# A change to a kernel

A Trainium2 kernel in raw Bass. Each change is traced through the code before it is run; then its result is given, and at the end why.

## The inputs

From the reference program:

~~~python
kernel_name = 'mk_vit_tower_d1_tok_img256_r4_a9f777'
~~~

The reference program's inputs, by name, type and shape:

~~~text
x: float32 [16, 1, 128, 512]
L0_tok_W: float32 [64, 64]
L0_tok_b: float32 [64]
L0_tok_pos_embed: float32 [1, 1024, 64]
L0_attn_kln_weight: float32 [8, 1, 8]
L0_attn_kln_bias: float32 [8, 1, 8]
L0_attn_vln_weight: float32 [8, 1, 8]
L0_attn_vln_bias: float32 [8, 1, 8]
L0_ffn_gate_w: float32 [64, 16]
L0_ffn_gate_b: float32 [16]
L0_ffn_w1: float32 [16, 64, 128]
L0_ffn_b1: float32 [16, 128]
L0_ffn_w2: float32 [16, 128, 64]
L0_ffn_b2: float32 [16, 64]
L0_ffn_gamma: float32 [64]
L0_ffn_beta: float32 [64]
~~~

## The kernel

This version passes the check below. Parts that the changes do not touch are left out, as marked.

~~~python
from contextlib import ExitStack
import concourse.bass as bass
from concourse import mybir
F32 = mybir.dt.float32
U32 = mybir.dt.uint32
ALU = mybir.AluOpType
ACT = mybir.ActivationFunctionType
AX_X = mybir.AxisListType.X
P = 128
B = 16
N = 1024
T = N // P
C = 64
# ... lines 14 to 16 left out
NE = 16
FH = 128
UN = P // NE
CHUNKS = FH // UN
W = 512
TILES = N // W
TT = W // P
# ... lines 24 to 30 stand in the diff
POOL_SLOTS = (1, 3, 5)
def on_pool(g):
    return g % BURST in POOL_SLOTS
def pool_gated(g):
    return g // BURST * len(POOL_SLOTS) + sum(x <= g % BURST for x in POOL_SLOTS)
def dve_gated(g):
    return g + 1 - pool_gated(g)
def has(batch):
    return 0 <= batch < B
def tower(nc, patches, tok_w, pos, vectors, kv_weight, kv_bias, per_row, w1, w2, b2, fixed, out):
    with ExitStack() as ctx:
        def sb(name, shape, dt=F32):
            return ctx.enter_context(nc.sbuf_tensor(name, shape, dt))
        def sem(name):
            return ctx.enter_context(nc.semaphore(name))
        fixed_sb = sb("fixed_sb", [P, 2 * P + NE + T])
        eye = fixed_sb[:, 0:P]
# ... lines 48 to 51 left out
        posb = sb("posb", [P, T * C])
# ... lines 53 to 58 left out
        kaug = kvaug[:, 0:2 * C]
        vaug = kvaug[:, 2 * C:3 * C]
# ... lines 61 to 63 left out
        w1f = sb("w1f", [P, CHUNKS * P])
# ... lines 65 to 67 left out
        nb1 = sb("nb1", [P, CHUNKS])
# ... lines 69 to 79 left out
        xin = [sb(f"xin{i}", [P, W]) for i in range(2)]
        h = [sb(f"h{i}", [P, T * C]) for i in range(2)]
        rstd1 = [sb(f"rstd1{i}", [P, T]) for i in range(2)]
# ... lines 83 to 95 left out
        naug = sb("naug", [P, T, C + 1])
        hcen = sb("hcen", [P, T * C])
        ht = sb("ht", [P, W])
        maug = sb("maug", [C + 1, C + 1])
        tm = sb("tm", [C + 1, C])
        am0 = sb("am0", [P, 2 * C])
        am = sb("am", [P, 2 * C])
        osc = sb("osc", [P, T * C])
# ... lines 104 to 110 left out
        xn = [sb(f"xn{i}", [P, T * C]) for i in range(3)]
        hb = [sb(f"hb{i}", [P, T * C]) for i in range(4)]
        xs = [sb(f"xs{i}", [P, W]) for i in range(2)]
        logit = sb("logit", [P, T * NE])
# ... lines 115 to 125 left out
        gat2 = sb("gat2", [P, T * NE])
        gates = sb("gates", [P, T * NE])
        spread = sb("spread", [P, N])
        gt = [sb(f"gt{i}", [P, N]) for i in range(2)]
        rl = [sb(f"rl{i}", [P, W]) for i in range(RRING)]
        hg = [sb(f"hg{i}", [P, W]) for i in range(GRING)]
        yt = sb("yt", [P, W])
        yc = sb("yc", [P, T * C])
        sq3 = sb("sq3", [P, T * C])
        ss3 = sb("ss3", [P, T])
        std3 = sb("std3", [P, T])
        rstd3 = sb("rstd3", [P, T])
# ... lines 138 to 147 stand in the diff
            sem(x) for x in ("pos_ready", "kv_weights", "ones_ready", "zero_ready"))
        nb1_ready, means_ready, centred, products_ready, bias_summed, out_weights = (
# ... lines 150 to 152 left out
        embedded, h_ready, sums_ready, hmean_ready, mean1_ready = (
            sem(x) for x in ("embedded", "h_ready", "sums_ready", "hmean_ready", "mean1_ready"))
# ... lines 155 to 159 left out
        ht_turned, ht_copied = sem("ht_turned"), sem("ht_copied")
        m_done, m_copied, t_done, t_copied, kv_done, am0_ready, am_ready = (
            sem(x) for x in ("m_done", "m_copied", "t_done", "t_copied", "kv_done", "am0_ready",
                             "am_ready"))
        attended, osc_ready, h2_ready, halves_ready, stats_ready = (
            sem(x) for x in ("attended", "osc_ready", "h2_ready", "halves_ready", "stats_ready"))
        std2_ready, nmean2_ready, rstd2_ready, shift2_ready, xn_ready, hb_ready = (
            sem(x) for x in ("std2_ready", "nmean2_ready", "rstd2_ready", "shift2_ready", "xn_ready",
                             "hb_ready"))
        x_turned, xs_ready = sem("x_turned"), sem("xs_ready")
        logits_done, logit_ready, top_ready, topi_ready, topf_ready, gap_ready, egap_ready = (
            sem(x) for x in ("logits_done", "logit_ready", "top_ready", "topi_ready", "topf_ready",
# ... lines 172 to 176 left out
        g_turned, g_copied = sem("g_turned"), sem("g_copied")
        s_done, relu_done = sem("s_done"), sem("relu_done")
        gated_dve, gated_pool = sem("gated_dve"), sem("gated_pool")
        y_pairs, y_copied, f_done = (sem(x) for x in ("y_pairs", "y_copied", "f_done"))
        yc_ready, ss3_ready, std3_ready = (sem(x) for x in ("yc_ready", "ss3_ready", "std3_ready"))
        rstd3_ready, yn_ready, yg_ready, res_ready = (
            sem(x) for x in ("rstd3_ready", "yn_ready", "yg_ready", "res_ready"))
# ... lines 184 to 189 stand in the diff
            return buf[:, :].rearrange("p (t c) -> p t c", t=T)
        def block_of(t):
# ... lines 192 to 194 left out
        def per_block(small, n=C):
            return small[:, :].unsqueeze(2).to_broadcast([P, T, n])
        def per_head(small):
            return small[:, :].unsqueeze(2).to_broadcast([P, GROUPS, HD])
        def over_blocks(row, n=C):
            return row[:, :].unsqueeze(1).to_broadcast([P, T, n])
# ... lines 201 to 205 left out
        def _(sp):
            sp.dma_start(posb[:, :], pos[:, :]).then_inc(pos_in, 16)
            def load_later_constants():
# ... lines 209 to 211 left out
                for row in range(2):
                    half = slice(row * C, (row + 1) * C)
# ... lines 214 to 235 left out
        def _(pool):
# ... lines 237 to 239 left out
            nc.gpsimd.memset(naug[:, :, C:C + 1], 1.0).then_inc(ones_ready, 1)
            nc.gpsimd.memset(epsc[:, :], EPS).then_inc(ones_ready, 1)
# ... lines 242 to 246 left out
            def center_tokens(k, par):
                pool.wait_ge(mean1_ready, k + 1)
                wait(pool, ht_turned, k)
                wait(pool, sqt_ready, k)
                nc.gpsimd.tensor_tensor(blocks(hcen), blocks(h[par]), per_block(nmean1),
                                        ALU.add).then_inc(hcen_ready, 1)
# ... lines 253 to 258 stand in the diff
                wait(pool, wt2_ready, k)
                nc.gpsimd.tensor_tensor(egap[:, :], euler[:, :], gap[:, :], ALU.pow).then_inc(egap_ready, 1)
            def gate_sum(k):
                pool.wait_ge(egap_ready, k + 1)
                wait(pool, wt1_ready, k)
                nc.gpsimd.tensor_tensor(gden[:, :], egap[:, :], one8[:, :], ALU.add).then_inc(gden_ready, 1)
            def experts(buf):
                return buf[:, :].rearrange("p (t e) -> p t e", e=NE)
# ... lines 267 to 278 left out
            def shift_again(k):
                pool.wait_ge(rstd2_ready, k + 1)
                pool.wait_ge(nmean2_ready, k + 1)
                wait(pool, xn_ready, k)
                nc.gpsimd.tensor_tensor(shift2[:, :], nmean2[:, :], rstd2[:, :],
                                        ALU.mult).then_inc(shift2_ready, 1)
# ... lines 285 to 289 left out
            def times_gamma(k):
                pool.wait_ge(yn_ready, k + 1)
                wait(pool, res_ready, k)
                nc.gpsimd.tensor_tensor(blocks(yg), blocks(yn), over_blocks(gam),
                                        ALU.mult).then_inc(yg_ready, 1)
            def add_residual(k):
                pool.wait_ge(yg_ready, k + 1)
                wait(pool, stored, 16 * k)
                nc.gpsimd.tensor_tensor(res[:, :], yg[:, :], hb[k % 4][:, :], ALU.add).then_inc(res_ready, 1)
            def gate_chunk(s, par, q):
                g = STEP * s + q
                n = pool_gated(g)
                pool.wait_ge(relu_done, n)
                wait(pool, y_pairs, (g - GRING) // 2 + 1)
# ... lines 304 to 333 stand in the diff
        @block.scalar
        def _(act):
            act.dma_start(vectors_sb[:, :], vectors.unsqueeze(0).to_broadcast([P, 3 * C + NE])).then_inc(pos_in, 16)
            act.dma_start(fixed_sb[:, :], fixed[:, :]).then_inc(embed_in, 16)
            act.wait_ge(ones_ready, 2)
            nc.scalar.activation(warm[:, :], epsc[:, :], ACT.Sqrt)
            def square_heads(k):
                act.wait_ge(hc_ready, k + 1)
                wait(act, hss_ready, k)
                nc.scalar.activation(sq1[:, :], hc[:, :], ACT.Square).then_inc(sq1_ready, 1)
            def square_tokens(k):
                act.wait_ge(hcen_ready, k + 1)
                wait(act, ss1_ready, k)
                nc.scalar.activation(sqt[:, :], hcen[:, :], ACT.Square).then_inc(sqt_ready, 1)
            def roots(k):
                act.wait_ge(ss1_ready, k + 1)
                wait(act, rstd1_ready, k)
                wait(act, den_ready, k)
                nc.scalar.activation(std1[:, :], ss1[:, :], ACT.Sqrt, bias=epsc[:, 0:1],
                                     scale=1.0 / C).then_inc(std1_ready, 1)
                act.wait_ge(hss_ready, k + 1)
                nc.scalar.activation(hstd[:, :], hss[:, :], ACT.Sqrt,
                                     scale=1.0 / (HD - 1)).then_inc(hstd_ready, 1)
# ... lines 357 to 366 stand in the diff
                wait(act, shift2_ready, k)
                nc.scalar.activation(std2[:, :], stats2[:, :, 1], ACT.Sqrt,
                                     bias=epsc[:, 0:1]).then_inc(std2_ready, 1)
                nc.scalar.activation(nmean2[:, :], stats2[:, :, 0], ACT.Copy,
                                     scale=-1.0).then_inc(nmean2_ready, 1)
            def normalise_again(k):
                act.wait_ge(shift2_ready, k + 1)
                wait(act, yc_ready, k - 2)
                wait(act, x_turned, k - 2)
                for t in range(T):
                    last = nc.scalar.activation(xn[k % 3][:, block_of(t)], h2[:, block_of(t)], ACT.Identity,
                                                bias=shift2[:, t:t + 1], scale=rstd2[:, t:t + 1])
                last.then_inc(xn_ready, 1)
# ... lines 380 to 386 stand in the diff
                nc.scalar.activation(spread[:, :].rearrange("p (g u) -> p g u", u=UN),
                                     gates[:, :].unsqueeze(2).to_broadcast([P, T * NE, UN]),
                                     ACT.Copy).then_inc(spread_ready, 1)
# ... lines 390 to 396 stand in the diff
                wait(act, f_done, k)
                nc.scalar.activation(yt[:, :], py[:, :], ACT.Copy).then_inc(y_copied, 1)
            def square_last(k):
                act.wait_ge(yc_ready, k + 1)
                for t in range(T):
                    last = nc.scalar.activation(sq3[:, block_of(t)], yc[:, block_of(t)], ACT.Square,
                                                accum_out=ss3[:, t:t + 1])
                last.then_inc(ss3_ready, 1)
# ... lines 405 to 409 left out
            def scale_last(k):
                act.wait_ge(rstd3_ready, k + 1)
                wait(act, yg_ready, k)
                for t in range(T):
                    last = nc.scalar.activation(yn[:, block_of(t)], yc[:, block_of(t)], ACT.Copy,
                                                scale=rstd3[:, t:t + 1])
                last.then_inc(yn_ready, 1)
            def relu(s, q):
                g = STEP * s + q
                n = pool_gated(g)
# ... lines 420 to 460 stand in the diff
            dve.wait_ge(pos_in, 2 * 16)
            nc.vector.tensor_tensor(blocks(posb), blocks(posb), over_blocks(tokb),
                                    ALU.add).then_inc(pos_ready, 1)
            dve.wait_ge(pos_ready, 1)
            def kv_diagonals():
                dve.wait_ge(embed_in, 3 * 16)
                nc.vector.tensor_scalar(kaug[0:C, :].rearrange("p (n c) -> p n c", n=2),
                                        eye[0:C, 0:C].unsqueeze(1).to_broadcast([C, 2, C]), kwv[:, 0:1],
                                        None, ALU.mult).then_inc(kv_weights, 1)
                nc.vector.tensor_scalar(vaug[0:C, :], eye[0:C, 0:C], kwv[:, 1:2], None,
                                        ALU.mult).then_inc(kv_weights, 1)
# ... lines 472 to 478 stand in the diff
            def token_sums(k):
                dve.wait_ge(sums_ready, k + 1)
                nc.vector.tensor_reduce(sum1[:, :], hsum[:, :].rearrange("p (t g) -> p t g", g=HEADS),
                                        AX_X, ALU.add).then_inc(sum1_ready, 1)
# ... lines 483 to 493 left out
            def head_squares(k):
                dve.wait_ge(sq1_ready, k + 1)
                wait(dve, hstd_ready, k)
                nc.vector.tensor_reduce(hss[:, :], heads(sq1), AX_X, ALU.add).then_inc(hss_ready, 1)
            def token_squares(k):
                dve.wait_ge(sqt_ready, k + 1)
                wait(dve, std1_ready, k)
                nc.vector.tensor_reduce(ss1[:, :], blocks(sqt), AX_X, ALU.add).then_inc(ss1_ready, 1)
            def groups(buf):
                return buf[:, :].rearrange("p (t g) -> p t g", g=HEADS)
            def token_scale(k, par):
                dve.wait_ge(std1_ready, k + 1)
                nc.vector.reciprocal(rstd1[par][:, :], std1[:, :]).then_inc(rstd1_ready, 1)
            def head_denominators(k):
                dve.wait_ge(std1_ready, k + 1)
                dve.wait_ge(hstd_ready, k + 1)
                nc.vector.scalar_tensor_tensor(groups(den), per_block(std1, HEADS), EPS, groups(hstd),
                                               ALU.mult, ALU.add).then_inc(den_ready, 1)
            def invert_heads(k):
                dve.wait_ge(den_ready, k + 1)
                nc.vector.reciprocal(rden[:, :], den[:, :]).then_inc(rden_ready, 1)
            def normalise_heads(k):
                dve.wait_ge(rden_ready, k + 1)
                wait(dve, m_done, k)
                nc.vector.tensor_tensor(
                    naug[:, :, 0:C].rearrange("p t (g d) -> p t g d", d=HD),
                    hc[:, :].rearrange("p (t g d) -> p t g d", g=HEADS, d=HD),
                    rden[:, :].rearrange("p (t g) -> p t g", g=HEADS).unsqueeze(3)
# ... lines 522 to 532 stand in the diff
                dve.wait_ge(am0_ready, k + 1)
                wait(dve, attended, k)
                nc.vector.tensor_tensor(am[:, :], am0[:, :], eye[:, :], ALU.add).then_inc(am_ready, 1)
# ... lines 536 to 542 stand in the diff
                    dve.wait_ge(h2_ready, k + 1)
                for t in range(half * TT, half * TT + TT):
                    last = nc.vector.bn_stats(halves[:, t, :], h2[:, t * C:(t + 1) * C])
                last.then_inc(halves_ready, 1)
            def aggregate(k):
# ... lines 548 to 550 left out
                for t in range(T):
                    last = nc.vector.bn_aggr(stats2[:, t, :], halves[:, t, :])
                last.then_inc(stats_ready, 1)
            def scale_again(k):
                dve.wait_ge(std2_ready, k + 1)
                wait(dve, xn_ready, k)
                nc.vector.reciprocal(rstd2[:, :], std2[:, :]).then_inc(rstd2_ready, 1)
            def experts(buf):
# ... lines 559 to 565 stand in the diff
                for t in range(T):
                    last = nc.vector.max(top[:, t, :], logit[:, t * NE:(t + 1) * NE])
                last.then_inc(top_ready, 1)
            def top_gap(k):
                dve.wait_ge(top_ready, k + 1)
                wait(dve, egap_ready, k)
                nc.vector.tensor_tensor(gap[:, :], top[:, :, 1], top[:, :, 0],
                                        ALU.subtract).then_inc(gap_ready, 1)
            def top_places(k):
                dve.wait_ge(top_ready, k + 1)
                for t in range(T):
                    last = nc.vector.max_index(topi[:, t, :], top[:, t, :], logit[:, t * NE:(t + 1) * NE])
                last.then_inc(topi_ready, 1)
            def places_as_floats(k):
                dve.wait_ge(topi_ready, k + 1)
                nc.vector.tensor_copy(topf[:, :, :], topi[:, :, 0:2]).then_inc(topf_ready, 1)
            def mark_experts(k):
                dve.wait_ge(topf_ready, k + 1)
                wait(dve, gates_ready, k)
                for hit, n in ((hit1, 0), (hit2, 1)):
                    last = nc.vector.tensor_tensor(
                        hit[:, :].rearrange("p (t e) -> p t e", e=NE), over_blocks(expert_no, NE),
                        topf[:, :, n:n + 1].to_broadcast([P, T, NE]), ALU.is_equal)
                last.then_inc(hits_ready, 1)
            def first_weight(k):
                dve.wait_ge(gden_ready, k + 1)
                wait(dve, gats_ready, 2 * k)
                nc.vector.reciprocal(wt1[:, :], gden[:, :]).then_inc(wt1_ready, 1)
            def gate_chunk(s, par, q):
                g = STEP * s + q
                c = q // TILES
                dve.wait_ge(s_done, g + 1)
                wait(dve, y_pairs, (g - GRING) // 2 + 1)
# ... lines 599 to 605 stand in the diff
                return buf[:, :].rearrange("p (n c) -> p n c", c=C)
            def centre_out_weights():
                dve.wait_ge(ffn_in, 5 * 16)
                dve.wait_ge(b2_in, 16)
                nc.vector.tensor_reduce(w2m[:, :], by_chunk(w2f), AX_X, ALU.add)
                nc.vector.tensor_reduce(b2m[:, :], b2f[:, :], AX_X, ALU.add).then_inc(means_ready, 1)
                nc.vector.tensor_scalar(nb1[:, :], b1s[:, :], -1.0, None, ALU.mult).then_inc(nb1_ready, 1)
                dve.wait_ge(means_ready, 1)
                nc.vector.scalar_tensor_tensor(by_chunk(w2s), w2m[:, :].unsqueeze(2).to_broadcast([P, CHUNKS, C]),
                                               -1.0 / C, by_chunk(w2f), ALU.mult, ALU.add).then_inc(centred, 1)
                nc.vector.scalar_tensor_tensor(b2c[:, :], b2m[:, :].to_broadcast([P, C]), -1.0 / C, b2f[:, :],
                                               ALU.mult, ALU.add).then_inc(centred, 1)
            def out_bias():
                dve.wait_ge(centred, 2)
                nc.vector.tensor_tensor(by_chunk(wb), by_chunk(w2s),
                                        b1s[:, :].unsqueeze(2).to_broadcast([P, CHUNKS, C]),
                                        ALU.mult).then_inc(products_ready, 1)
                dve.wait_ge(products_ready, 1)
                nc.vector.tensor_reduce(wbs[:, :], wb[:, :].rearrange("p (n c) -> p c n", c=C), AX_X,
                                        ALU.add).then_inc(bias_summed, 1)
                nc.vector.tensor_reduce(wbt[:, :], wb[:, :].rearrange("p (r m c) -> p c r m", r=ROUNDS, c=C)
                                        [:, :, :, BURST // TILES - 1], AX_X, ALU.add).then_inc(bias_summed, 1)
                dve.wait_ge(bias_summed, 2)
                nc.vector.tensor_tensor(b2x[:, :], wbs[:, :], b2c[:, :], ALU.add).then_inc(out_weights, 1)
                nc.vector.tensor_tensor(b2y[:, :], wbt[:, :], b2c[:, :], ALU.add).then_inc(out_weights, 1)
            def add_ffn(k):
# ... lines 632 to 775 stand in the diff
                pe.wait_ge(gated_dve, dve_gated(g + 1))
                pe.wait_ge(gated_pool, pool_gated(g + 1))
                if c == 0:
                    wait(pe, y_copied, s)
                for tile in range(TILES):
                    last = nc.tensor.matmul(py[tile * C:(tile + 1) * C, :], w2s[:, c * C:(c + 1) * C],
                                            hg[(g + tile) % GRING][:, :], start=c == 0, stop=c == CHUNKS - 1,
                                            skip_group_check=True)
                if c == 0:
                    if s == 0:
                        pe.wait_ge(out_weights, 2)
                    for tile in range(TILES):
                        last = nc.tensor.matmul(py[tile * C:(tile + 1) * C, :], (b2x, b2y)[tile][:, :],
                                                gt[par][:, tile * W:(tile + 1) * W], start=False, stop=False,
                                                skip_group_check=True)
# ... lines 791 to 799 stand in the diff
                    hidden(s, par, q)
            def second_layer(s, par, r):
# ... lines 802 to 841 stand in the diff
           L0_ffn_w2, L0_ffn_b2, L0_ffn_gamma, L0_ffn_beta):
# ... lines 843 to 845 left out
    patches = np.asarray(x).reshape(B, 16, 8, 64, 8).transpose(0, 2, 4, 1, 3).reshape(B, C, P, TT, 2)
    w1 = np.asarray(L0_ffn_w1).reshape(NE, C, CHUNKS, UN).transpose(1, 2, 0, 3).reshape(C, CHUNKS * P)
    w2 = np.asarray(L0_ffn_w2).reshape(NE, CHUNKS, UN, C).transpose(0, 2, 1, 3).reshape(P, CHUNKS * C)
    b1 = np.asarray(L0_ffn_b1).reshape(NE, CHUNKS, UN).transpose(0, 2, 1).reshape(P, CHUNKS)
# ... lines 850 to 882 left out
~~~

## The check

Each version is built for the chip and then run in the instruction-level simulator with its race detector on. The run must end, and the outputs must be finite and agree with the reference within bounds. A version can fail by a data race, a semaphore race, a deadlock, NaN or inf, wrong values, a read of memory that it has not written, or a refusal by the build. The simulator fills memory that was never written with NaN and refuses most reads of bytes that still belong to an earlier tile.

## Change 1, to the kernel above

~~~diff
--- before.py
+++ after.py
@@ -24,7 +24,7 @@
 STEP = CHUNKS * TILES
 ROUNDS = 4
 BURST = STEP // ROUNDS
-SRING = 5
+BANKS = BURST - 1
 GRING = 2 * BURST
 RRING = 4
 EPS = 1e-5
@@ -138,10 +138,8 @@
         yn = sb("yn", [P, T * C])
         yg = sb("yg", [P, T * C])
         res = sb("res", [P, T * C])
-        ps = [ctx.enter_context(nc.psum_tensor(f"ps{i}", [P, W], F32)) for i in range(SRING)]
+        ps = [ctx.enter_context(nc.psum_tensor(f"ps{i}", [P, W], F32)) for i in range(BANKS)]
         py = ctx.enter_context(nc.psum_tensor("py", [P, W], F32))
-        pa = ctx.enter_context(nc.psum_tensor("pa", [P, W], F32))
-        pm = ctx.enter_context(nc.psum_tensor("pm", [P, W], F32))
         pos_in, embed_in, ffn_in = sem("pos_in"), sem("embed_in"), sem("ffn_in")
         sparse_in, b2_in = sem("sparse_in"), sem("b2_in")
         pos_ready, kv_weights, ones_ready, zero_ready = (
@@ -184,6 +182,8 @@
         def wait(eng, s, value):
             if value > 0:
                 eng.wait_ge(s, value)
+        def bank_of(g):
+            return g % BURST % BANKS
         def tile_of(q):
             return slice(q % TILES * W, (q % TILES + 1) * W)
         def blocks(buf):
@@ -253,6 +253,7 @@
             def add_attention(k, par):
                 pool.wait_ge(osc_ready, k + 1)
                 wait(pool, hb_ready, k)
+                wait(pool, xn_ready, k)
                 nc.gpsimd.tensor_tensor(h2[:, :], osc[:, :], h[par][:, :], ALU.add).then_inc(h2_ready, 1)
             def exp_gap(k):
                 pool.wait_ge(gap_ready, k + 1)
@@ -304,30 +305,26 @@
                 pool.wait_ge(g_copied, 2 * s + 2)
                 nc.gpsimd.tensor_tensor(hg[g % GRING][:, :], rl[n % RRING][:, :], gt[par][:, tile_of(q)],
                                         ALU.mult).then_inc(gated_pool, 1)
-            def gate_burst(s, par, r):
-                for n in POOL_SLOTS:
-                    gate_chunk(s, par, r * BURST + n)
-                    if r == 3 and n == POOL_SLOTS[0] and has(s + 2):
-                        shift_again(s + 2)
             def step(s, par):
                 for r in range(ROUNDS):
                     if has(s):
-                        gate_burst(s, par, r)
-                    elif r == 3 and has(s + 2):
-                        shift_again(s + 2)
-                    if r == 0 and has(s - 3):
-                        add_residual(s - 3)
+                        for n in POOL_SLOTS:
+                            gate_chunk(s, par, r * BURST + n)
+                    if r == 0 and has(s + 3):
+                        center_tokens(s + 3, 1 - par)
                     if r == 0 and has(s + 1):
                         add_beta(s + 1)
+                    if r == 1 and has(s + 2):
+                        add_attention(s + 2, par)
                     if r == 1 and has(s + 1):
                         exp_gap(s + 1)
                         gate_sum(s + 1)
-                    if r == 2 and has(s + 2):
-                        add_attention(s + 2, par)
+                    if r == 2 and has(s - 3):
+                        add_residual(s - 3)
                     if r == 2 and has(s + 1):
                         weigh_experts(s + 1)
-                    if r == 3 and has(s + 3):
-                        center_tokens(s + 3, 1 - par)
+                    if r == 3 and has(s + 2):
+                        shift_again(s + 2)
                     if r == 3 and has(s - 2):
                         times_gamma(s - 2)
             pipeline(pool, step)
@@ -357,10 +354,10 @@
             def copy_ht(k):
                 act.wait_ge(ht_turned, k + 1)
                 wait(act, attended, k)
-                nc.scalar.activation(ht[:, :], pm[:, :], ACT.Copy).then_inc(ht_copied, 1)
+                nc.scalar.activation(ht[:, :], ps[1][:, :], ACT.Copy).then_inc(ht_copied, 1)
             def copy_t(k):
                 act.wait_ge(t_done, k + 1)
-                nc.scalar.activation(tm[:, :], pa[0:C + 1, 128:128 + C], ACT.Copy).then_inc(t_copied, 1)
+                nc.scalar.activation(tm[:, :], ps[3][0:C + 1, 0:C], ACT.Copy).then_inc(t_copied, 1)
             def root_again(k):
                 act.wait_ge(stats_ready, k + 1)
                 wait(act, rstd2_ready, k)
@@ -380,7 +377,7 @@
             def copy_x(k, par):
                 act.wait_ge(x_turned, k + 1)
                 wait(act, s_done, STEP * (k - 1))
-                nc.scalar.activation(xs[par][:, :], pm[:, :], ACT.Copy).then_inc(xs_ready, 1)
+                nc.scalar.activation(xs[par][:, :], ps[1][:, :], ACT.Copy).then_inc(xs_ready, 1)
             def spread_gates(k):
                 act.wait_ge(gates_ready, k + 1)
                 wait(act, g_turned, 2 * k)
@@ -390,7 +387,7 @@
             def copy_gates(k, par, half):
                 act.wait_ge(g_turned, 2 * k + half + 1)
                 wait(act, y_pairs, CHUNKS * (k - 1))
-                nc.scalar.activation(gt[par][:, half * W:(half + 1) * W], (pm, pa)[half][:, :],
+                nc.scalar.activation(gt[par][:, half * W:(half + 1) * W], ps[1 + half][:, :],
                                      ACT.Copy).then_inc(g_copied, 1)
             def copy_y(k):
                 act.wait_ge(y_pairs, CHUNKS * (k + 1))
@@ -420,41 +417,41 @@
                 c = q // TILES
                 act.wait_ge(s_done, g + 1)
                 wait(act, gated_pool, n - RRING)
-                nc.scalar.activation(rl[n % RRING][:, :], ps[g % SRING][:, :], ACT.Relu,
+                nc.scalar.activation(rl[n % RRING][:, :], ps[bank_of(g)][:, :], ACT.Relu,
                                      bias=b1s[:, c:c + 1]).then_inc(relu_done, 1)
             def relu_burst(s, r):
                 for n in POOL_SLOTS:
                     relu(s, r * BURST + n)
             def step(s, par):
                 for r in range(ROUNDS):
-                    if r == 3 and has(s + 2):
-                        root_again(s + 2)
                     if has(s):
                         relu_burst(s, r)
                     if r == 0 and has(s + 2):
-                        roots(s + 2)
+                        copy_t(s + 2)
                     if r == 0 and has(s + 1):
                         copy_x(s + 1, 1 - par)
+                    if r == 0 and has(s + 3):
+                        square_heads(s + 3)
                     if r == 0 and has(s - 1):
                         copy_y(s - 1)
-                    if r == 1 and has(s + 2):
-                        copy_t(s + 2)
-                        copy_ht(s + 2)
+                    if r == 0 and has(s + 3):
+                        square_tokens(s + 3)
                     if r == 1 and has(s - 2):
                         square_last(s - 2)
                         root_last(s - 2)
                         scale_last(s - 2)
+                    if r == 1 and has(s + 3):
+                        roots(s + 3)
                     if r == 2 and has(s + 3):
-                        square_heads(s + 3)
+                        copy_ht(s + 3)
                     if r == 2 and has(s + 1):
                         spread_gates(s + 1)
-                    if r == 3 and has(s + 2):
-                        normalise_again(s + 2)
                     if r == 3 and has(s + 1):
                         copy_gates(s + 1, 1 - par, 0)
                         copy_gates(s + 1, 1 - par, 1)
-                    if r == 3 and has(s + 3):
-                        square_tokens(s + 3)
+                    if r == 3 and has(s + 2):
+                        root_again(s + 2)
+                        normalise_again(s + 2)
             pipeline(act, step)
         @block.vector
         def _(dve):
@@ -472,7 +469,7 @@
             def add_position(k, par):
                 dve.wait_ge(embedded, k + 1)
                 wait(dve, h2_ready, k - 1)
-                nc.vector.tensor_tensor(h[par][:, :], pm[:, :], posb[:, :], ALU.add).then_inc(h_ready, 1)
+                nc.vector.tensor_tensor(h[par][:, :], ps[2][:, :], posb[:, :], ALU.add).then_inc(h_ready, 1)
             def head_sums(k, par):
                 dve.wait_ge(h_ready, k + 1)
                 nc.vector.tensor_reduce(hsum[:, :], heads(h[par]), AX_X, ALU.add).then_inc(sums_ready, 1)
@@ -522,11 +519,11 @@
                     .to_broadcast([P, T, HEADS, HD]), ALU.mult).then_inc(n_ready, 1)
             def copy_m(k):
                 dve.wait_ge(m_done, k + 1)
-                nc.vector.tensor_copy(maug[:, :], pa[0:C + 1, 0:C + 1]).then_inc(m_copied, 1)
+                nc.vector.tensor_copy(maug[:, :], ps[3][0:C + 1, 0:C + 1]).then_inc(m_copied, 1)
             def attention_matrix(k):
                 dve.wait_ge(kv_done, k + 1)
                 nc.vector.tensor_tensor(am0[:, :].rearrange("p (n c) -> p n c", n=2),
-                                        pa[:, 256:256 + C].unsqueeze(1).to_broadcast([P, 2, C]),
+                                        ps[4][:, 0:C].unsqueeze(1).to_broadcast([P, 2, C]),
                                         mask_n[:, :].rearrange("p (n c) -> p n c", n=2),
                                         ALU.mult).then_inc(am0_ready, 1)
             def add_identity(k):
@@ -536,7 +533,7 @@
             def scale_attention(k, par):
                 dve.wait_ge(attended, k + 1)
                 wait(dve, h2_ready, k)
-                nc.vector.tensor_tensor(blocks(osc), blocks(pa), per_block(rstd1[par]),
+                nc.vector.tensor_tensor(blocks(osc), blocks(ps[2]), per_block(rstd1[par]),
                                         ALU.mult).then_inc(osc_ready, 1)
             def statistics(k, half):
                 if half == 0:
@@ -559,7 +556,7 @@
                 return buf[:, :].rearrange("p (t e) -> p t e", e=NE)
             def add_gate_bias(k):
                 dve.wait_ge(logits_done, k + 1)
-                nc.vector.tensor_tensor(experts(logit), pm[:, 0:T * NE].rearrange("p (t e) -> p t e", e=NE),
+                nc.vector.tensor_tensor(experts(logit), ps[1][:, 0:T * NE].rearrange("p (t e) -> p t e", e=NE),
                                         over_blocks(gbias, NE), ALU.add).then_inc(logit_ready, 1)
             def top_values(k):
                 dve.wait_ge(logit_ready, k + 1)
@@ -599,7 +596,7 @@
                 dve.wait_ge(g_copied, 2 * s + q % TILES + 1)
                 if s == 0 and q == 0:
                     dve.wait_ge(nb1_ready, 1)
-                nc.vector.scalar_tensor_tensor(hg[g % GRING][:, :], ps[g % SRING][:, :], nb1[:, c:c + 1],
+                nc.vector.scalar_tensor_tensor(hg[g % GRING][:, :], ps[bank_of(g)][:, :], nb1[:, c:c + 1],
                                                gt[par][:, tile_of(q)], ALU.max,
                                                ALU.mult).then_inc(gated_dve, 1)
             def by_chunk(buf):
@@ -632,144 +629,186 @@
                 dve.wait_ge(f_done, k + 1)
                 dve.wait_ge(xn_ready, k + 1)
                 wait(dve, yn_ready, k)
-                nc.vector.tensor_tensor(yc[:, :], pm[:, :], xn[k % 3][:, :], ALU.add).then_inc(yc_ready, 1)
+                nc.vector.tensor_tensor(yc[:, :], ps[4][:, :], xn[k % 3][:, :], ALU.add).then_inc(yc_ready, 1)
             def invert_last(k):
                 dve.wait_ge(std3_ready, k + 1)
                 nc.vector.reciprocal(rstd3[:, :], std3[:, :]).then_inc(rstd3_ready, 1)
-            def gate_burst(s, par, r):
-                for n in range(BURST):
-                    if n not in POOL_SLOTS:
-                        gate_chunk(s, par, r * BURST + n)
-                    if r == 3 and n == 2 and has(s + 2):
-                        scale_again(s + 2)
             def step(s, par):
                 for r in range(ROUNDS):
-                    if r == 1 and has(s + 2):
-                        copy_m(s + 2)
-                    if r == 1 and has(s + 1):
-                        add_gate_bias(s + 1)
-                    if r == 2 and has(s + 2):
+                    if has(s):
+                        for n in range(BURST):
+                            if n not in POOL_SLOTS:
+                                gate_chunk(s, par, r * BURST + n)
+                    if r == 0 and has(s + 2):
                         attention_matrix(s + 2)
                         add_identity(s + 2)
-                    if r == 2 and has(s + 3):
+                    if r == 0 and has(s + 3):
                         add_position(s + 3, 1 - par)
-                    if r == 3 and has(s - 1):
-                        add_ffn(s - 1)
-                    if has(s):
-                        gate_burst(s, par, r)
-                    elif r == 3 and has(s + 2):
-                        scale_again(s + 2)
-                    if r == 0 and has(s + 2):
-                        token_scale(s + 2, par)
-                        head_denominators(s + 2)
-                        invert_heads(s + 2)
-                        normalise_heads(s + 2)
-                    if r == 0 and s == -2:
-                        kv_diagonals()
-                    if r == 1 and has(s + 1):
-                        top_values(s + 1)
-                        top_gap(s + 1)
-                        top_places(s + 1)
-                        places_as_floats(s + 1)
-                        mark_experts(s + 1)
-                    if r == 1 and has(s - 2):
-                        invert_last(s - 2)
-                    if r == 1 and s == -1:
-                        out_bias()
-                    if r == 2 and has(s + 2):
-                        scale_attention(s + 2, par)
-                    if r == 2 and has(s + 1):
-                        first_weight(s + 1)
-                    if r == 2 and has(s + 3):
                         head_sums(s + 3, 1 - par)
                         token_sums(s + 3)
                         token_mean(s + 3)
                         center_heads(s + 3, 1 - par)
-                    if r == 2 and s == -2:
-                        centre_out_weights()
-                    if r == 2 and has(s + 2):
+                    if r == 1 and has(s + 1):
+                        add_gate_bias(s + 1)
+                    if r == 1 and has(s + 2):
+                        scale_attention(s + 2, par)
+                    if r == 1 and has(s - 2):
+                        invert_last(s - 2)
+                    if r == 1 and has(s + 1):
+                        top_values(s + 1)
+                        top_gap(s + 1)
+                    if r == 1 and has(s + 3):
+                        head_squares(s + 3)
+                        token_squares(s + 3)
+                    if r == 1 and s == -1:
+                        out_bias()
+                    if r == 2 and has(s + 1):
+                        top_places(s + 1)
+                        places_as_floats(s + 1)
+                        mark_experts(s + 1)
+                        first_weight(s + 1)
+                    if r == 2 and has(s + 3):
+                        token_scale(s + 3, 1 - par)
+                        head_denominators(s + 3)
+                        invert_heads(s + 3)
+                        normalise_heads(s + 3)
+                    if r == 2 and s == -3:
+                        kv_diagonals()
+                    if r == 3 and has(s + 2):
                         statistics(s + 2, 0)
                         statistics(s + 2, 1)
                         aggregate(s + 2)
                     if r == 3 and has(s + 3):
-                        head_squares(s + 3)
-                        token_squares(s + 3)
+                        copy_m(s + 3)
+                    if r == 3 and has(s - 1):
+                        add_ffn(s - 1)
+                    if r == 3 and has(s + 2):
+                        scale_again(s + 2)
+                    if r == 3 and s == -3:
+                        centre_out_weights()
             pipeline(dve, step)
         @block.tensor
         def _(pe):
             pe.wait_ge(sparse_in, 2 * 16)
+            def slot_read(g):
+                if on_pool(g):
+                    pe.wait_ge(relu_done, pool_gated(g))
+                else:
+                    pe.wait_ge(gated_dve, dve_gated(g))
+            def bank_after_slot(s, r, n):
+                if has(s):
+                    slot_read(STEP * s + r * BURST + n)
             def embed_patches(k, par):
                 pe.wait_ge(loaded, 16 * (k + 1))
-                wait(pe, ht_copied, k)
+                bank_after_slot(k - 3, 0, 2)
+                wait(pe, g_copied, 2 * k - 4)
                 for j in range(TT):
-                    last = nc.tensor.matmul(pm[:, j * P:(j + 1) * P], xin[par][:, j * P:(j + 1) * P],
+                    last = nc.tensor.matmul(ps[2][:, j * P:(j + 1) * P], xin[par][:, j * P:(j + 1) * P],
                                             wt[:, :], start=True, stop=True)
                 last.then_inc(embedded, 1)
             def turn_tokens(k):
+                if k == 0:
+                    pe.wait_ge(embed_in, 3 * 16)
                 pe.wait_ge(hcen_ready, k + 1)
-                pe.wait_ge(h_ready, k + 1)
-                wait(pe, logit_ready, k)
+                bank_after_slot(k - 3, 2, 1)
+                wait(pe, logit_ready, k - 1)
                 for j in range(TT):
-                    last = nc.tensor.transpose(pm[:, j * P:(j + 1) * P], hcen[:, j * P:(j + 1) * P], eye[:, :])
+                    last = nc.tensor.transpose(ps[1][:, j * P:(j + 1) * P], hcen[:, j * P:(j + 1) * P], eye[:, :])
                 last.then_inc(ht_turned, 1)
             def gram(k):
+                if k == 0:
+                    pe.wait_ge(ones_ready, 2)
                 pe.wait_ge(n_ready, k + 1)
-                wait(pe, g_copied, 2 * k - 2)
+                bank_after_slot(k - 3, 3, 3)
+                wait(pe, t_copied, k)
                 for t in range(T):
-                    last = nc.tensor.matmul(pa[0:C + 1, 0:C + 1], naug[:, t, :], naug[:, t, :],
+                    last = nc.tensor.matmul(ps[3][0:C + 1, 0:C + 1], naug[:, t, :], naug[:, t, :],
                                             start=(t == 0), stop=(t == T - 1))
                 last.then_inc(m_done, 1)
             def times_v(k):
+                if k == 0:
+                    pe.wait_ge(kv_weights, 2)
                 pe.wait_ge(m_copied, k + 1)
-                nc.tensor.matmul(pa[0:C + 1, 128:128 + C], maug[:, :], vaug[:, :], start=True,
+                bank_after_slot(k - 2, 0, 3)
+                nc.tensor.matmul(ps[3][0:C + 1, 0:C], maug[:, :], vaug[:, :], start=True,
                                  stop=True).then_inc(t_done, 1)
             def times_k(k):
                 pe.wait_ge(t_copied, k + 1)
-                nc.tensor.matmul(pa[:, 256:256 + C], kaug[:, :], tm[:, :], start=True,
+                bank_after_slot(k - 2, 0, 4)
+                wait(pe, yc_ready, k - 3)
+                nc.tensor.matmul(ps[4][:, 0:C], kaug[:, :], tm[:, :], start=True,
                                  stop=True).then_inc(kv_done, 1)
             def attention(k):
                 pe.wait_ge(am_ready, k + 1)
                 pe.wait_ge(ht_copied, k + 1)
+                bank_after_slot(k - 2, 1, 2)
+                pe.wait_ge(h_ready, min(k + 2, B))
                 for j in range(TT):
-                    last = nc.tensor.matmul(pa[:, j * P:(j + 1) * P], ht[:, j * P:(j + 1) * P], am[:, :],
+                    last = nc.tensor.matmul(ps[2][:, j * P:(j + 1) * P], ht[:, j * P:(j + 1) * P], am[:, :],
                                             start=True, stop=True)
                 last.then_inc(attended, 1)
             def turn_x(k):
                 pe.wait_ge(xn_ready, k + 1)
-                pe.wait_ge(h_ready, min(k + 2, B))
-                wait(pe, g_copied, 2 * k)
+                bank_after_slot(k - 1, 0, 1)
+                wait(pe, g_copied, 2 * k - 1)
                 for j in range(TT):
-                    last = nc.tensor.transpose(pm[:, j * P:(j + 1) * P], xn[k % 3][:, j * P:(j + 1) * P], eye[:, :])
+                    last = nc.tensor.transpose(ps[1][:, j * P:(j + 1) * P], xn[k % 3][:, j * P:(j + 1) * P], eye[:, :])
                 last.then_inc(x_turned, 1)
             def gate_logits(k, par):
+                if k == 0:
+                    pe.wait_ge(ffn_in, 5 * 16)
                 pe.wait_ge(xs_ready, k + 1)
+                bank_after_slot(k - 1, 1, 1)
                 for j in range(TT):
-                    last = nc.tensor.matmul(pm[:, 2 * j * NE:2 * (j + 1) * NE], xs[par][:, j * P:(j + 1) * P],
+                    last = nc.tensor.matmul(ps[1][:, 2 * j * NE:2 * (j + 1) * NE], xs[par][:, j * P:(j + 1) * P],
                                             gw2[:, :], start=True, stop=True)
                 last.then_inc(logits_done, 1)
             def turn_gates(k, half):
                 pe.wait_ge(spread_ready, k + 1)
+                bank_after_slot(k - 1, 3, 1 + half)
                 if half == 0:
-                    pe.wait_ge(h_ready, min(k + 3, B))
-                    wait(pe, yc_ready, k - 1)
+                    pe.wait_ge(ht_copied, min(k + 3, B))
                 else:
                     pe.wait_ge(osc_ready, min(k + 2, B))
                 for j in range(TT):
                     b = 2 * j + half
-                    last = nc.tensor.transpose((pm, pa)[half][:, j * P:(j + 1) * P],
+                    last = nc.tensor.transpose(ps[1 + half][:, j * P:(j + 1) * P],
                                                spread[:, b * P:(b + 1) * P], eye[:, :])
                 last.then_inc(g_turned, 1)
+            def small_read(s, r, n):
+                if (r, n) in ((0, 1), (0, 2)):
+                    pe.wait_ge(g_copied, 2 * s + n)
+                if (r, n) == (0, 3):
+                    pe.wait_ge(m_copied, min(s + 3, B))
+                if (r, n) == (0, 4):
+                    wait(pe, yc_ready, s - 1)
+                if (r, n) == (1, 1):
+                    pe.wait_ge(xs_ready, min(s + 2, B))
+                if (r, n) == (1, 2):
+                    pe.wait_ge(h_ready, min(s + 4, B))
+                if (r, n) == (1, 3):
+                    pe.wait_ge(t_copied, min(s + 3, B))
+                if (r, n) == (1, 4):
+                    pe.wait_ge(am0_ready, min(s + 3, B))
+                if (r, n) == (2, 1):
+                    pe.wait_ge(logit_ready, min(s + 2, B))
+                if (r, n) == (2, 2):
+                    pe.wait_ge(osc_ready, min(s + 3, B))
+                if (r, n) == (3, 1):
+                    pe.wait_ge(ht_copied, min(s + 4, B))
             def hidden(s, par, q):
                 g = STEP * s + q
+                r, n = divmod(q, BURST)
                 c = q // TILES
-                if g >= SRING and on_pool(g - SRING):
-                    pe.wait_ge(relu_done, pool_gated(g - SRING))
-                elif g >= SRING:
-                    pe.wait_ge(gated_dve, dve_gated(g - SRING))
+                if n == BURST - 1:
+                    slot_read(g - n)
+                elif g >= BURST:
+                    slot_read(g - 1 if n == 0 else g - BURST)
+                small_read(s, r, n)
                 if q == 0:
                     pe.wait_ge(xs_ready, s + 1)
                 rows = slice(q % TILES * C, (q % TILES + 1) * C)
-                nc.tensor.matmul(ps[g % SRING][:, :], w1f[rows, c * P:(c + 1) * P], xs[par][rows, :],
+                nc.tensor.matmul(ps[bank_of(g)][:, :], w1f[rows, c * P:(c + 1) * P], xs[par][rows, :],
                                  start=True, stop=True).then_inc(s_done, 1)
             def combine(s, par, c):
                 g = STEP * s + TILES * c
@@ -791,9 +830,10 @@
                 last.then_inc(y_pairs, 1)
             def tokens_again(k):
                 pe.wait_ge(y_copied, k + 1)
-                pe.wait_ge(h_ready, min(k + 5, B))
+                bank_after_slot(k + 1, 3, 4)
+                pe.wait_ge(am0_ready, min(k + 4, B))
                 for j in range(TT):
-                    last = nc.tensor.transpose(pm[:, j * P:(j + 1) * P], yt[:, j * P:(j + 1) * P], eye[:, :])
+                    last = nc.tensor.transpose(ps[4][:, j * P:(j + 1) * P], yt[:, j * P:(j + 1) * P], eye[:, :])
                 last.then_inc(f_done, 1)
             def first_layer(s, par, r):
                 for q in range(r * BURST, (r + 1) * BURST):
@@ -802,40 +842,34 @@
                 for c in range(r * BURST // TILES, (r + 1) * BURST // TILES):
                     combine(s, par, c)
             def step(s, par):
-                if s == -2:
-                    pe.wait_ge(embed_in, 3 * 16)
-                    pe.wait_ge(ones_ready, 2)
                 for r in range(ROUNDS):
                     if has(s):
                         first_layer(s, par, r)
+                    if r == 0 and has(s + 2):
+                        times_v(s + 2)
+                    if r == 0 and has(s + 3):
+                        embed_patches(s + 3, 1 - par)
+                    if r == 0 and has(s + 2):
+                        times_k(s + 2)
                     if r == 0 and has(s + 1):
                         turn_x(s + 1)
+                    if r == 1 and has(s + 1):
+                        gate_logits(s + 1, 1 - par)
                     if r == 1 and has(s + 2):
-                        turn_tokens(s + 2)
-                        times_v(s + 2)
-                    if r == 2 and has(s - 1):
-                        tokens_again(s - 1)
-                    if r == 2 and has(s + 2):
                         attention(s + 2)
+                    if r == 2 and has(s + 3):
+                        turn_tokens(s + 3)
                     if r == 3 and has(s + 1):
                         turn_gates(s + 1, 0)
                         turn_gates(s + 1, 1)
+                    if r == 3 and has(s + 3):
+                        gram(s + 3)
+                    if r == 3 and has(s - 1):
+                        tokens_again(s - 1)
                     if r == 0 and has(s - 1):
                         second_layer(s - 1, 1 - par, ROUNDS - 1)
                     elif has(s) and r > 0:
                         second_layer(s, par, r - 1)
-                    if r == 0 and s == -1:
-                        pe.wait_ge(ffn_in, 5 * 16)
-                    if r == 0 and has(s + 1):
-                        gate_logits(s + 1, 1 - par)
-                    if r == 0 and has(s + 2):
-                        gram(s + 2)
-                    if r == 0 and s == -2:
-                        pe.wait_ge(kv_weights, 2)
-                    if r == 1 and has(s + 2):
-                        times_k(s + 2)
-                    if r == 1 and has(s + 3):
-                        embed_patches(s + 3, 1 - par)
             pipeline(pe, step)
 def kernel(x, L0_tok_W, L0_tok_b, L0_tok_pos_embed, L0_attn_kln_weight, L0_attn_kln_bias,
            L0_attn_vln_weight, L0_attn_vln_bias, L0_ffn_gate_w, L0_ffn_gate_b, L0_ffn_w1, L0_ffn_b1,
~~~

### Trace

**Step 1, hunks in order.**
- `SRING` goes and `BANKS = BURST - 1` comes.
- PSUM: `ps` grows to BANKS tensors, `py` stays, and `pa` and `pm` go.
- `bank_of(g)` is new.
- Pool: `add_attention` gains a wait on `xn_ready`, and `step` is reordered.
- ACT: `copy_ht`, `copy_t`, `copy_x`, `copy_gates` and `relu` read `ps` banks, and `step` is reordered.
- DVE: `add_position`, `copy_m`, `attention_matrix`, `scale_attention`, `add_gate_bias`, `gate_chunk` and `add_ffn` read `ps` banks. The gates now come first in each round, and `add_ffn` comes after them.
- PE: `slot_read`, `bank_after_slot` and `small_read` are new, all small matmuls move to banks 1 to 4, and `step` is reordered.

**Step 2, sizes.** CHUNKS = 16, TILES = 2, STEP = 32, BURST = 8, BANKS = 7, GRING = 16. Each [128, 512] F32 tensor is 2 KiB per partition, so 7 + 1 fills exactly the 8 banks. Slots 0 to 6 map to banks 0 to 6, and slot 7 maps to bank 0. Widths of 65, 64 and 128 columns fit. Each operand is read by ACT or DVE and none by Pool, so access is legal. DVE takes one PSUM input in each changed instruction.

**Step 3, slot reuse.** In `hidden`, n = 7 does `slot_read(g - n)`, the slot 0 reader. n = 0 waits for `g - 1`, slot 7 of the previous burst. The others wait for `g - 8`. For g = 7, dve_gated(0) = 1. For g = 8, dve_gated(7) = 8 - 3 = 5, and the DVE slots 0, 2, 4, 6, 7 number five. For g = 9, relu_done ≥ pool_gated(1) = 1. The counts agree.

**Step 4, small results against the next slot, middle step s = 5.**
- (0,1) and (0,2) need turn_gates(5): g_copied 11 and 12.
- (0,3) needs gram(7): m_copied 8.
- (0,4) needs tokens_again(3): yc_ready 4.
- (1,1) needs turn_x(6): xs_ready 7.
- (1,2) needs embed_patches(8): h_ready 9.
- (1,3) and (1,4) need times_v(7) and times_k(7): counts of 8.
- (2,1) needs gate_logits(6): logit_ready 7.
- (2,2) needs attention(7): osc_ready 8.
- (3,1) needs turn_tokens(8): ht_copied 9.

All match the lines of `small_read`. They run only inside `hidden`, so only where `has(s)` holds.

**Step 5, filling steps, where no slots exist.** Is embed_patches(1) at s = -2 ordered after add_position(0)? turn_tokens(0) at s = -3 already waited for `hcen_ready` 1, which follows from h. For embed_patches(2) at s = -1, the earlier bank 2 use is attention(0). PE passed gram(1), which waits for `n_ready` 2, and DVE writes that after scale_attention(0). turn_x(0) follows turn_tokens(1) in bank 1: `xn_ready` 1 comes from ACT behind copy_ht(1). turn_tokens(2) waits for logit_ready 1. times_k(1) follows attention(0), which waited for am_ready 1. These close.

**Step 6, can the order deadlock?** In step s, round 0, PE issues times_v, embed_patches, times_k and turn_x, then second_layer(s-1, 3). times_k needs copy_t, which is ACT's first small job of round 0. ACT's square_heads(s+3) needs DVE's add_position, after attention_matrix(s+2), which needs times_k. copy_y(s-1) comes after that and needs the last combines, which PE reaches. In round 3, turn_gates(s+1) needs ht_copied s+4 (ACT round 2) and osc_ready s+3 (DVE round 1). gram(s+3) needs n_ready (DVE round 2). tokens_again(s-1) needs y_copied s (ACT round 0). The DVE order copy_m, add_ffn, scale_again follows PE's gram, tokens_again. root_again needs aggregate, which comes earlier. No cycle shows.

**Step 7, ring hg.** For g = 32s + 7, the gate waits for y_pairs 16s - 4, delivered by second_layer(s-1, 2) in step s-1. For g = 32s + 15 it waits for 16s, delivered in round 0 of step s. Both precede it. `copy_gates(s+1)` waits for y_pairs 16s, which covers every reader of the old gt. The new xn_ready wait in add_attention(s+2) asks for s+2, written in round 3 of step s-1.

**Step 8, the draining steps.** Bank 4 is used by slot 4, times_k and tokens_again. Is each tokens_again ordered after add_ffn's read of the previous one? In a middle step, `if (r, n) == (0, 4): wait(pe, yc_ready, s - 1)` does it. times_k also has `wait(pe, yc_ready, k - 3)`.

Step s = B = 16 has no slots and no times_k. There tokens_again(15) issues with these waits:
- `pe.wait_ge(y_copied, 16)`.
- `bank_after_slot(16, 3, 4)`, which is empty because has(16) is false.
- `pe.wait_ge(am0_ready, min(19, 16))`, that is 16, met in step 13.

The bank's previous content is tokens_again(14), written in step 15 round 3. Its reader is add_ffn(14): `nc.vector.tensor_tensor(yc[:, :], ps[4][:, :], ...)`, signalling yc_ready 15. PE has no wait for 15. Its last one was at (15,0,4), for yc_ready 14.

**Step 9, is there an indirect order?** y_copied 16 comes from copy_y(15), in ACT's step 16 round 0. It waits for y_pairs 256 and f_done 15, both PE signals. ACT first waits for yc_ready 15 in square_last(14), at step 16 round 1, behind copy_y(15). y_pairs 256 needs all gates of step 15. On DVE those are round 3 gates of step 15, and add_ffn(14) now stands after them in the same round, so the gate count says nothing about it. Pool's round 3 gates of step 15 follow add_residual(12) and times_gamma(12), neither of which depends on yc of 14. No other semaphore reaches PE in step 16 before round 3.

In the old order `if r == 3 and has(s - 1): add_ffn(s - 1)` stood before `gate_burst`, so the gates of round 3 carried the order. That carrier is gone.

**Step 10, the memory effect.** The final transposes write bank 4 over all partitions while DVE's read of it is unordered. The Trainium skill's PSUM page says TensorE and VectorE on one bank and quadrant at once is a collision, and must be semaphore-guarded. The left-out `pipeline` only drives `step` as far as printed lines show.

**Step 11, weighing.** Slot and small-result handoffs close in middle steps, and fill steps close through DVE and ACT order. The fault is at the drain: tokens_again(15) against add_ffn(14) on ps[4]. Actual timing probably leaves the read finished, so values would stay right, but a race detector that follows semaphore order should report it. The forecast is a data race near the end of the run.

Verdict before the run: it fails with a data race (chance of passing: 8 in 100).

### Result

The version deadlocked.

~~~text
DeadlockException: Deadlock detected!
simulate(): machine quiescent with 15 timeline(s) still parked — deadlock:
  Core 0: PL waits for an instruction of its own.
  Core 0: PL is stuck at I-448 (TensorTensor, kernel.py:289): res_ready (Sem187) is 0 and must be >= 1. PL I-484 (TensorTensor, kernel.py:299) would add 1, but comes 19 instructions after this wait, on the same engine; 15 more instructions would add to it.
  Core 0: DVE is stuck at I-4003 (EventSemaphore, just before kernel.py:590): gden_ready (Sem165) is 4 and must be >= 5. PL I-470 (TensorTensor, kernel.py:265) would add 1, but comes 12 instructions after I-448, where PL is stuck; 11 more instructions would add to it.
  Core 0: PE is stuck at I-6911 (Matmult, kernel.py:820): gated_pool (Sem177) is 39 and must be >= 40. PL I-452 (TensorTensor, kernel.py:306) would add 1, but comes 2 instructions after I-448, where PL is stuck; 152 more instructions would add to it.
  Core 0: SP is stuck at I-80 (DMACopy, kernel.py:225): res_ready (Sem187) is 0 and must be >= 1. PL I-484 (TensorTensor, kernel.py:299) would add 1, but comes 19 instructions after I-448, where PL is stuck; 15 more instructions would add to it.
  Core 0: ACT i
~~~

## Trying a fix

PL waits for `res_ready` 1 at line 289 while its own increment at line 299, `add_residual`, comes 19 instructions later; DVE, PE and SP wait behind PL, and the ACT entry is cut off. The `gated_pool` count of 39 is 3 * 12 + 3, so PL has passed only round 0's gates of step 3. Line 289 is left out but likely lies in `add_beta(4)`, which rewrites `hb[0]` after `add_residual(0)` reads it. Change 1 moved `add_residual(s - 3)` from round 0, before `add_beta(s + 1)`, to round 2. A repair must issue the residual first; moving it back needs no larger `hb` ring. The race of steps 8 and 9 also needs a `yc_ready` wait in `tokens_again`.

~~~diff
--- before.py
+++ after.py
@@ -311,4 +311,6 @@
                         for n in POOL_SLOTS:
                             gate_chunk(s, par, r * BURST + n)
+                    if r == 0 and has(s - 3):
+                        add_residual(s - 3)
                     if r == 0 and has(s + 3):
                         center_tokens(s + 3, 1 - par)
@@ -320,6 +322,4 @@
                         exp_gap(s + 1)
                         gate_sum(s + 1)
-                    if r == 2 and has(s - 3):
-                        add_residual(s - 3)
                     if r == 2 and has(s + 1):
                         weigh_experts(s + 1)
@@ -833,4 +833,5 @@
                 bank_after_slot(k + 1, 3, 4)
                 pe.wait_ge(am0_ready, min(k + 4, B))
+                wait(pe, yc_ready, k)
                 for j in range(TT):
                     last = nc.tensor.transpose(ps[4][:, j * P:(j + 1) * P], yt[:, j * P:(j + 1) * P], eye[:, :])
~~~

`add_residual(s - 3)` needs `times_gamma` and a store of earlier steps, so round 0 can issue it, and `add_beta` then finds its count. In `tokens_again(k)`, `yc_ready` k comes from `add_ffn(k - 1)` one step earlier, so the new wait closes the drain race without a cycle. No memory is added. The remaining risk is a fault in steps the first run never reached, or in left-out waits that relied on the old order; the printed bank handoffs close. Chance of passing: 85 in 100.

The patched version passed the check.

The pass confirms that moving `add_residual` ends the deadlock; the printed calls place line 289 in `add_beta`: between the third gate of round 0 and the first of round 1 in step 3, Pool issues only `center_tokens(6)` and `add_beta(4)`, and the printed `center_tokens` has no wait on `res_ready`. That `add_beta(4)` writes `hb[0]` rests on left-out lines. "A repair must issue the residual first" is too strong: five `hb` buffers, with matching guards, could also serve. The patch cures, and gives up only the residual's place in round 2. The `yc_ready` wait adds order only in step 16; no run tested it alone, nor was the patched version run on a chip.

## Why change 1 failed

A wait cannot be met by a later instruction of its own in-order queue; the message shows this rule. Before the change, the residual stood ahead of `add_beta` in the same round, so the slot's reader had been issued. The Trainium skill's tensor-engine page calls the GpSimdE queue strict FIFO, so a chip would hang too (not run). For the drain, the rule is that a PSUM bank's overwrite waits for its last read.

The trace in hindsight. Step 6 asked about deadlock but followed only PE, ACT and DVE; no step walked Pool's new order. Step 1 reduced it to "`step` is reordered", and "No cycle shows" assumed that queue was harmless.

The printed code had the warning: `hb` has four buffers, `add_residual` reads `hb[k % 4]`, and s - 3 and s + 1 name the same slot. With a slot guard the move makes a self-wait; without one, the refill would come before the read.

The recounted ring and bank numbers of steps 3, 4 and 7 hold. The unordered pair of steps 8 and 9, add_ffn(14) against tokens_again(15) on `ps[4]`, also holds on the printed lines, but it lies in step 16 and the failing run stopped in step 3. The patched version orders the pair, so no run showed the race. Step 11 ranked it first only because the earlier stop was missed.

To carry over. When calls are reordered within one engine's schedule, take each ring of buffers they share and check, at the first wrap, that the read freeing a slot is still issued before the call that refills it.
